# A change to a kernel

A Trainium2 kernel in Tile for eight cores. Each change is traced through the code before it is run; then its result is given, and at the end why.

## The inputs

From the reference program:

~~~python
kernel_name = 'mk_xattn_ffn_d1_seqx_r8_5ba744'
~~~

The reference program's inputs, by name, type and shape, before any split over the cores:

~~~text
x: bfloat16 [16, 256, 128]
ctx_768: bfloat16 [16, 1601, 96]
L0_xattn_Wq: bfloat16 [128, 1024]
L0_xattn_Wk: bfloat16 [96, 1024]
L0_xattn_Wv: bfloat16 [96, 1024]
L0_xattn_Wo: bfloat16 [1024, 128]
L0_xattn_bo: bfloat16 [128]
L0_ffn_router_weight: bfloat16 [32, 128]
L0_ffn_router_bias: bfloat16 [32]
L0_ffn_gate_w: bfloat16 [32, 64, 128]
L0_ffn_up_w: bfloat16 [32, 64, 128]
L0_ffn_down_w: bfloat16 [32, 128, 64]
L0_ffn_shared_gate_w: bfloat16 [128, 128]
L0_ffn_shared_up_w: bfloat16 [128, 128]
L0_ffn_shared_down_w: bfloat16 [128, 128]
~~~

## The kernel

This version passes the check below.

~~~python
from contextlib import ExitStack
from concourse import bass, mybir
from concourse.bass import MemoryType
from concourse.kernels.custom_comms.mesh import tile_mesh_allgather_device
F32 = mybir.dt.float32
F16 = mybir.dt.float16
BF16 = mybir.dt.bfloat16
ALU = mybir.AluOpType
ACTF = mybir.ActivationFunctionType
ENG = mybir.EngineType
PSUM = MemoryType.PSUM
NK = 1601
NT = 13
TAIL = NK - 12 * 128
SHIFT = 64.0
NV = 13
def input_shard_spec():
    s = ("core_a", "core_b", "hbm")
    return {"x": (s, None, None), "ctx_768": (s, None, None)}
class Background:
    def __init__(self):
        self.reset()
    def reset(self):
        self.step = 0
        self.queue = []
        self.pe = self.dve = self.act = 0
        self.credit = 140
        self.forced = False
        self.done = 0
    def add(self, name, gen, due):
        at = next((k for k, i in enumerate(self.queue) if i[3] > due), len(self.queue))
        self.queue.insert(at, [name, gen, self.step, due])
    def run_one(self, item):
        try:
            pe, dve, wait = next(item[1])
            item[2] = self.step + wait
            self.pe -= pe
            self.dve -= dve
        except StopIteration:
            self.queue.remove(item)
    def fill(self, pe, dve):
        self.pe = min(self.pe + pe, pe)
        self.dve = min(self.dve + dve, dve)
        self.act = min(self.act + self.credit, self.credit)
        while self.pe > 0 and self.dve > 0:
            item = next((i for i in self.queue if i[2] <= self.step), None)
            if item is None:
                return
            self.run_one(item)
    def finish(self, name=None):
        while True:
            last = next((i for i in self.queue if i[0] == name), None)
            if not self.queue or (name and last is None):
                return
            self.forced = True
            self.run_one(next(i for i in self.queue if i is last or not name or not i[0].startswith("post")))
            self.forced = False
def kernel(tc, ins, outs):
    nc = tc.nc
    out = outs[0]
    x_d, ctx_d = ins["x"], ins["ctx_768"]
    with ExitStack() as es:
        cp = es.enter_context(tc.tile_pool(name="const", bufs=1))
        wp = es.enter_context(tc.tile_pool(name="work", bufs=3))
        kp = es.enter_context(tc.tile_pool(name="kt", bufs=NV))
        pp = es.enter_context(tc.tile_pool(name="pt", bufs=4))
        dp = es.enter_context(tc.tile_pool(name="dr", bufs=1, space=MemoryType.DRAM))
        ps_s = es.enter_context(tc.tile_pool(name="ps_s", bufs=3, space=PSUM))
        ps_a = es.enter_context(tc.tile_pool(name="ps_a", bufs=2, space=PSUM))
        ps_m = es.enter_context(tc.tile_pool(name="ps_m", bufs=3, space=PSUM))
        es.enter_context(tc.manual_schedule(engines={ENG.PE, ENG.Activation, ENG.DVE, ENG.Pool}))
        vcopy, acopy = nc.vector.tensor_copy, nc.scalar.copy
        def mm_tile(shape, dt=F32):
            return ps_m.tile(shape, dt, tag="mm", name="mm")
        x_sb = cp.tile([128, 4, 128], BF16, name="x_sb")
        ctx_sb = cp.tile([128, 2, NT, 96], BF16, name="ctx_sb")
        wqT = cp.tile([128, 8, 128], BF16, name="wqT")
        wkT = cp.tile([128, 8, 96], BF16, name="wkT")
        wv_sb = cp.tile([96, 1024], BF16, name="wv_sb")
        wo_sb = cp.tile([128, 8, 128], BF16, name="wo_sb")
        bo_sb = cp.tile([128, 128], BF16, name="bo_sb")
        rb_sb = cp.tile([128, 32], BF16, name="rb_sb")
        rwT_sb = cp.tile([128, 1, 32], BF16, name="rwT_sb")
        gT = cp.tile([128, 17, 128], BF16, name="gT")
        uT = cp.tile([128, 17, 128], BF16, name="uT")
        dT = cp.tile([128, 17, 128], BF16, name="dT")
        d_sb = cp.tile([128, 17, 128], BF16, name="d_sb")
        ld = nc.sync.dma_start
        xv = [x_d[0, :, :].rearrange("(p j) h -> p j h", p=128), x_d[1, :, :].rearrange("(j p) h -> p j h", p=128)]
        cv = [ctx_d[b, 0:1536, :].rearrange("(p j) c -> p j c", p=128) for b in range(2)]
        ldt = nc.sync.dma_start_transpose
        ld(out=x_sb[:, 0:2, :], in_=xv[0])
        ld(out=ctx_sb[:, 0, 0:4, :], in_=cv[0][:, 0:4, :])
        ldt(out=wkT[:, 0:4, :], in_=ins["L0_xattn_Wk"][:, 0:512])
        ldt(out=wqT[:, 0:4, :], in_=ins["L0_xattn_Wq"][:, 0:512])
        ld(out=wv_sb[:], in_=ins["L0_xattn_Wv"][:, :])
        ld(out=ctx_sb[:, 0, 4:12, :], in_=cv[0][:, 4:12, :])
        ld(out=ctx_sb[0:TAIL, 0, 12, :], in_=ctx_d[0, 1536:NK, :])
        ldt(out=wkT[:, 4:8, :], in_=ins["L0_xattn_Wk"][:, 512:1024])
        ldt(out=wqT[:, 4:8, :], in_=ins["L0_xattn_Wq"][:, 512:1024])
        ld(out=x_sb[:, 2:4, :], in_=xv[1])
        ld(out=ctx_sb[:, 1, 0:12, :], in_=cv[1])
        ld(out=ctx_sb[0:TAIL, 1, 12, :], in_=ctx_d[1, 1536:NK, :])
        ldt(out=rwT_sb[:], in_=ins["L0_ffn_router_weight"][:, :])
        ld(out=bo_sb[:], in_=ins["L0_xattn_bo"][:].partition_broadcast(128))
        ld(out=rb_sb[:], in_=ins["L0_ffn_router_bias"][:].partition_broadcast(128))
        ld(out=wo_sb[:], in_=ins["L0_xattn_Wo"][:, :].rearrange("(c p) d -> p c d", p=128))
        ld(out=d_sb[:, 0:16, :].rearrange("p c (k i) -> p (c k) i", k=2),
           in_=ins["L0_ffn_down_w"][:, :, :].rearrange("e h i -> h e i"))
        ld(out=d_sb[:, 16, :], in_=ins["L0_ffn_shared_down_w"][:, :])
        for w, (routed, shared) in ((gT, ("gate_w", "shared_gate_w")), (uT, ("up_w", "shared_up_w"))):
            ldt(out=w[:, 0:16, :].rearrange("h c i -> h (c i)").unsqueeze(1),
                in_=ins["L0_ffn_" + routed][:, :, :].rearrange("e i h -> (e i) h"))
            ldt(out=w[:, 16:17, :], in_=ins["L0_ffn_" + shared][:, :])
        ldt(out=dT[:], in_=d_sb[:].rearrange("h c i -> h (c i)"))
        idb = cp.tile([128, 128], BF16, name="idb")
        idh = cp.tile([128, 128], F16, name="idh")
        idf = cp.tile([128, 128], F32, name="idf")
        warm = cp.tile([128, 512], BF16, name="warm")
        nc.vector.memset(warm[:], 0.0)
        nc.gpsimd.memset(idf[:], 0.0)
        nc.gpsimd.affine_select(out=idf[:], in_=idf[:], compare_op=ALU.not_equal, fill=1.0, base=0,
                                pattern=[[-1, 128]], channel_multiplier=1)
        nhalf = cp.tile([128, 4], F32, name="nhalf")
        nc.gpsimd.memset(nhalf[:], -0.5)
        vcopy(out=idb[:], in_=idf[:])
        vcopy(out=idh[:], in_=idf[:])
        def pe_warm(n, cols=512):
            w = ps_a.tile([128, 512], F32, name="acc", tag="acc")
            for _ in range(n):
                nc.tensor.matmul(w[:, 0:cols], warm[:, 0:128], warm[:, 0:cols], start=True, stop=True)
        pe_warm(6)
        def ln_stats(src, mv, t):
            st = wp.tile([128, 6], F32, name="st", tag="st")
            nc.vector.bn_stats(out=st[:], in_=src)
            nc.vector.bn_aggr(out=mv[:, t, :], in_=st[:])
        def ln_rstd(mv, rs, t0, t1):
            nc.vector.tensor_scalar(out=rs[:, t0:t1], in0=mv[:, t0:t1, 1], scalar1=1e-5, scalar2=None, op0=ALU.add)
            nc.gpsimd.tensor_tensor(out=rs[:, t0:t1], in0=rs[:, t0:t1], in1=nhalf[:, t0:t1], op=ALU.pow)
        def ln_apply(dst, src, mv, rs, t):
            nc.vector.tensor_scalar(out=dst, in0=src, scalar1=mv[:, t, 0:1], scalar2=rs[:, t:t + 1],
                                    op0=ALU.subtract, op1=ALU.mult)
        xn = cp.tile([128, 4, 128], F16, name="xn")
        xnT = cp.tile([128, 512], F16, name="xnT")
        mva = cp.tile([128, 4, 2], F32, name="mva")
        rsa = cp.tile([128, 4], F32, name="rsa")
        def ln1_stats(b):
            for t in (2 * b, 2 * b + 1):
                ln_stats(x_sb[:, t, :], mva, t)
            ln_rstd(mva, rsa, 2 * b, 2 * b + 2)
        def ln1_apply(b):
            for t in (2 * b, 2 * b + 1):
                ln_apply(xn[:, t, :], x_sb[:, t, :], mva, rsa, t)
        def ln1_tr(b, eng):
            pt = mm_tile([128, 256], F16)
            for i in range(2):
                nc.tensor.transpose(pt[:, i * 128:(i + 1) * 128], xn[:, 2 * b + i, :], idh[:])
            eng(out=xnT[:, b * 256:(b + 1) * 256], in_=pt[:])
        ctxT = cp.tile([97, 2, NK], BF16, name="ctxT")
        QP = cp.tile([97, 2, 16, 256], F16, name="QP")
        nc.gpsimd.memset(ctxT[96:97, 0, :], SHIFT)
        nc.gpsimd.memset(QP[96:97, 0, 0:2, :], 0.0)
        def ctx_transpose(b, j0, j1, eng):
            pt = mm_tile([96, 1024], BF16)
            for j in range(j0, j1):
                n = 128 if j < 12 else TAIL
                nc.tensor.transpose(pt[:, (j - j0) * 128:(j - j0) * 128 + n], ctx_sb[0:n, b, j, :],
                                    idb[0:n, 0:n])
            n = min(NK, j1 * 128) - j0 * 128
            eng(out=ctxT[0:96, b, j0 * 128:j0 * 128 + n], in_=pt[:, 0:n])
        Am = cp.tile([128, 16, 96], F16, name="Am")
        def a_mm(p0, p1, e1, e2):
            n = p1 - p0
            ms = [mm_tile([128, 4, 96]) for _ in range(2)]
            for p in range(p0, p1):
                for sd in range(2):
                    o = sd * 64
                    nc.tensor.matmul(ms[sd][:, p - p0, :], wqT[o:o + 64, p, :], wkT[o:o + 64, p, :],
                                     start=True, stop=True)
            av = Am[:].rearrange("c (p s) d -> c p s d", s=2)
            for sd, e in enumerate((e1, e2)):
                e(out=av[:, p0:p1, sd, :], in_=ms[sd][:, 0:n, :])
        def q_proj(b, p):
            if (b, p) == (0, 0):
                for i, eng in enumerate((acopy, vcopy)):
                    m = mm_tile([96, 256])
                    nc.tensor.matmul(m[:], Am[:, i, :], xnT[:, 0:256], start=True, stop=True)
                    eng(out=QP[0:96, b, i, :], in_=m[:])
            else:
                m = mm_tile([96, 2, 256])
                for i in range(2):
                    nc.tensor.matmul(m[:, i, :], Am[:, 2 * p + i, :], xnT[:, b * 256:(b + 1) * 256], start=True, stop=True)
                vcopy(out=QP[0:96, b, 2 * p:2 * p + 2, :], in_=m[:])
        VT = {}
        def v_alloc(b, p):
            VT[b, p] = kp.tile([128, NT, 2, 65], F16, name="vt", tag="vt")
            nc.gpsimd.memset(VT[b, p][:, :, :, 64:65], 1.0)
        def v_proj(b, p, c, eng=None):
            v = VT[b, p]
            j0, j1 = 4 * c, min(4 * c + 4, NT)
            n = 128 if c < 3 else TAIL
            m = mm_tile([128, 4, 2, 64])
            for j in range(j0, j1):
                nc.tensor.matmul(m[0:n, j - j0, :, :], ctxT[0:96, b, j * 128:j * 128 + n],
                                 wv_sb[:, p * 128:(p + 1) * 128], start=True, stop=True)
            (eng or vcopy)(out=v[0:n, j0:j1, :, 0:64], in_=m[0:n, 0:j1 - j0, :, :])
        ln1_stats(0)
        ctx_transpose(0, 0, 4, acopy)
        pe_warm(2)
        a_mm(0, 1, acopy, acopy)
        ln1_apply(0)
        ln1_tr(0, vcopy)
        v_alloc(0, 0)
        q_proj(0, 0)
        v_proj(0, 0, 0, acopy)
        pe_warm(2)
        sel = cp.tile([32, 2048], F16, name="sel")
        tiny = cp.tile([128, 32], F32, name="tiny")
        gs_t = [cp.tile([128, 8], F32, name="gs%d" % t) for t in range(4)]
        def late_consts():
            nc.gpsimd.memset(sel[:], 1.0)
            nc.gpsimd.affine_select(out=sel[:], in_=sel[:], compare_op=ALU.is_ge, fill=0.0, base=0,
                                    pattern=[[1, 2048]], channel_multiplier=-64)
            nc.gpsimd.affine_select(out=sel[:], in_=sel[:], compare_op=ALU.is_ge, fill=0.0, base=63,
                                    pattern=[[-1, 2048]], channel_multiplier=64)
            nc.gpsimd.memset(onesf[:], 1.0)
            nc.gpsimd.iota(tiny[:], pattern=[[-1, 32]], base=0, channel_multiplier=0,
                           allow_small_or_imprecise_dtypes=True)
            nc.gpsimd.tensor_scalar(out=tiny[:], in0=tiny[:], scalar1=1e-20, scalar2=0.0, op0=ALU.mult, op1=ALU.add)
            for t in range(4):
                nc.gpsimd.memset(gs_t[t][:], -3e38)
        rwT = cp.tile([128, 32], F32, name="rwT")
        xb = cp.tile([128, 4, 128], F32, name="xb")
        rbf = cp.tile([128, 32], F32, name="rbf")
        def small_prep():
            nc.gpsimd.tensor_scalar(out=rwT[:], in0=rwT_sb[:, 0, :], scalar1=0.5, scalar2=0.0, op0=ALU.mult, op1=ALU.add)
            for t in range(4):
                nc.gpsimd.tensor_tensor(out=xb[:, t, :], in0=x_sb[:, t, :], in1=bo_sb[:], op=ALU.add)
            nc.gpsimd.tensor_scalar(out=rbf[:], in0=rb_sb[:], scalar1=2.0, scalar2=1.0, op0=ALU.mult, op1=ALU.add)
        nc.gpsimd.memset(QP[96:97, 0, 2:16, :], 0.0)
        nc.gpsimd.memset(ctxT[96:97, 1, :], SHIFT)
        nc.gpsimd.memset(QP[96:97, 1, :, :], 0.0)
        bg = Background()
        def g_q(b, p):
            q_proj(b, p)
            yield 262, 598, 0
        def g_v(b, p):
            while bg.done < 8 * b + p - NV + 1:
                yield 0, 0, 1
            v_alloc(b, p)
            for c in range(4):
                v_proj(b, p, c)
                yield (264, 598, 0) if c < 3 else (66, 200, 0)
        def g_start():
            ctx_transpose(0, 4, 8, vcopy)
            yield 264, 600, 0
            v_proj(0, 0, 1)
            yield 264, 598, 0
            ctx_transpose(0, 8, 13, vcopy)
            yield 330, 700, 0
            v_proj(0, 0, 2)
            yield 264, 598, 0
            v_proj(0, 0, 3)
            yield 66, 200, 0
        def g_a(p0, p1):
            a_mm(p0, p1, vcopy, vcopy)
            yield 100 * (p1 - p0), 800, 0
        def g_b1():
            ln1_stats(1)
            yield 0, 700, 3
            ln1_apply(1)
            yield 0, 400, 1
            ln1_tr(1, vcopy)
            yield 131, 330, 0
            for j0, j1 in ((0, 4), (4, 8), (8, 12), (12, 13)):
                ctx_transpose(1, j0, j1, vcopy)
                yield 264, 598, 0
        def g_w():
            late_consts()
            small_prep()
            yield 0, 0, 8
            m = mm_tile([128, 32])
            nc.tensor.matmul(m[:], onesf[:], rwT[:], start=True, stop=True)
            nc.vector.scalar_tensor_tensor(out=rwT[:], in0=m[:], scalar=-1.0 / 128, in1=rwT[:], op0=ALU.mult, op1=ALU.add)
            yield 66, 100, 0
        OT = [cp.tile([128, 8, 128], F16, name="oT%d" % t) for t in range(4)]
        RL = cp.tile([128, 64], F32, name="RL")
        fin_a = cp.tile([128, 386], BF16, name="fin_a")
        fin_b = cp.tile([64, 256], BF16, name="fin_b")
        rl_used = [0]
        class Unit:
            def __init__(self, b, tiles, p):
                self.b, self.tiles, self.p = b, tiles, p
                self.nq = len(tiles)
                self.w = 128 * self.nq
                self.per = 2 // self.nq
                self.q0 = (tiles[0] % 2) * 128
                self.steps = [list(range(j, min(j + self.per, 12))) for j in range(0, 12, self.per)] + [[12]]
                self.acc = None
                self.sims, self.pts = {}, {}
            def rows(self, i):
                return 128 if self.steps[i][0] < 12 else TAIL
            def sim(self, i):
                if i == 0:
                    bg.finish("q%d_%d" % (self.b, self.p))
                s = ps_s.tile([128, self.per, 2, self.w], F32, name="s", tag="s")
                n = self.rows(i)
                for k, j in enumerate(self.steps[i]):
                    nc.tensor.matmul(s[0:n, k, :, :], ctxT[:, self.b, j * 128:j * 128 + n],
                                     QP[:, self.b, 2 * self.p:2 * self.p + 2, self.q0:self.q0 + self.w],
                                     start=True, stop=True)
                self.sims[i] = s
            def exp(self, i):
                n, nj = self.rows(i), len(self.steps[i])
                pt = pp.tile([128, self.per, 2, self.w], BF16, name="pt", tag="pt")
                nc.scalar.activation(out=pt[0:n, 0:nj, :, :], in_=self.sims.pop(i)[0:n, 0:nj, :, :], func=ACTF.Exp,
                                     scale=0.125)
                self.pts[i] = pt
            def av(self, i):
                if self.acc is None:
                    bg.finish("v%d_%d" % (self.b, self.p))
                    self.acc = ps_a.tile([128, 4, 128], F32, name="acc", tag="acc")
                n, pt = self.rows(i), self.pts.pop(i)
                for k, j in enumerate(self.steps[i]):
                    for h in range(2):
                        for t in range(self.nq):
                            nc.tensor.matmul(self.acc[:, h * self.nq + t, 0:65], pt[0:n, k, h, t * 128:t * 128 + 128],
                                             VT[self.b, self.p][0:n, j, h, :],
                                             start=(j == 0 and h == 0 and t == 0), stop=(j == 12),
                                             skip_group_check=True)
                if i == len(self.steps) - 1:
                    self.norm()
            def norm(self):
                bg.done += 1
                nq, ns = self.nq, 2 * self.nq
                rl = RL[:, rl_used[0]:rl_used[0] + ns]
                rl_used[0] += ns
                nc.vector.reciprocal(out=rl, in_=self.acc[:, 0:ns, 64])
                on = wp.tile([128, 2, 2, 64], F16, name="on", tag="on")
                nc.vector.tensor_tensor(
                    out=on[:, 0:nq, :, :].rearrange("q t h d -> q h t d"),
                    in0=self.acc[:, 0:ns, 0:64].rearrange("q (h t) d -> q h t d", t=nq),
                    in1=rl.rearrange("q (h t) -> q h t", t=nq).unsqueeze(3).to_broadcast([128, 2, nq, 64]),
                    op=ALU.mult)
                def g():
                    yield 0, 100, 3
                    tp = mm_tile([128, nq, 128], F16)
                    for i in range(nq):
                        nc.tensor.transpose(tp[:, i, :], on[:, i, :, :], idh[:])
                    for i, t in enumerate(self.tiles):
                        vcopy(out=OT[t][:, self.p, :], in_=tp[:, i, :])
                    yield 66 * nq, 200 * nq, 0
                bg.add("fin%d_%d" % (self.tiles[0], self.p), g(), -1)
        posts = {}
        def post_bufs(nt, key):
            n = nt * 128
            if key in posts:
                posts[key]["routed"] = 0
                return posts[key]
            posts[key] = dict(
                key=key, nt=nt, n=n, routed=0,
                x1=cp.tile([128, nt, 128], F32, name="x1" + key),
                xn2=cp.tile([128, nt, 128], F32, name="xn2" + key),
                xnTf=cp.tile([128, n], F32, name="xnTf" + key),
                xnTh=cp.tile([128, n], F16, name="xnTh" + key),
                wT=cp.tile([32, n], F16, name="wT" + key),
                hid=cp.tile([128, 17, n], F16, name="hid" + key),
                mv=cp.tile([128, 2, 2], F32, name="mv" + key),
                rs=cp.tile([128, 2], F32, name="rs" + key))
            if key != "t":
                posts[key]["wd"] = dp.tile([32, n], F16, name="wd" + key)
                posts[key]["wb"] = cp.tile([128, 16, n], F16, name="wb" + key)
            return posts[key]
        def wo_mm(y, t, c):
            nc.tensor.matmul(y, OT[t][:, c, :], wo_sb[:, c, :], start=(c == 0), stop=(c == 7))
        def x1_stats(B, i, t, y):
            nc.vector.tensor_tensor(out=B["x1"][:, i, :], in0=y, in1=xb[:, t, :], op=ALU.add)
            ln_stats(B["x1"][:, i, :], B["mv"], i)
        def x1_transpose(B):
            tp = mm_tile([128, 512])
            for i in range(B["nt"]):
                nc.tensor.transpose(tp[:, i * 128:(i + 1) * 128], B["xn2"][:, i, :], idf[:])
            return tp[:, 0:B["n"]]
        def g_wo(B, tiles):
            for i, t in enumerate(tiles):
                y = mm_tile([128, 128])
                for c in range(4):
                    wo_mm(y[:], t, c)
                yield 264, 0, 0
                for c in range(4, 8):
                    wo_mm(y[:], t, c)
                x1_stats(B, i, t, y[:])
                yield 264, 500, 0
            nt = len(tiles)
            ln_rstd(B["mv"], B["rs"], 0, nt)
            yield 0, 100, 3
            for i in range(nt):
                ln_apply(B["xn2"][:, i, :], B["x1"][:, i, :], B["mv"], B["rs"], i)
            yield 0, 200 * nt, 4
            tp = x1_transpose(B)
            vcopy(out=B["xnTh"][:], in_=tp)
            vcopy(out=B["xnTf"][:], in_=tp)
            yield 132 * nt, 400 * nt, 3
        def router_logits(B):
            lg = mm_tile([128, B["nt"], 32])
            for i in range(B["nt"]):
                nc.tensor.matmul(lg[:, i, :], B["xnTf"][:, i * 128:(i + 1) * 128], rwT[:], start=True, stop=True)
            return lg
        def router_tanh(B, lg, scale=1.0):
            th = wp.tile([128, B["nt"], 32], F32, name="rth", tag="rth")
            nc.scalar.activation(out=th[:], in_=lg[:], func=ACTF.Tanh, scale=scale)
            return th
        def router_pick(B, th, t, scale):
            nt = B["nt"]
            def tl(name, shape, dt=F32):
                return wp.tile([128] + shape, dt, name=name, tag=name)
            v = nc.vector
            sf = tl("sf", [nt, 32])
            v.tensor_tensor(out=sf[:], in0=th[:], in1=rbf[:].unsqueeze(1).to_broadcast([128, nt, 32]), op=ALU.add)
            yield
            m8 = tl("m8", [nt, 4, 8])
            for i in range(nt):
                for g in range(4):
                    v.max(out=m8[:, i, g, :], in_=sf[:, i, g * 8:(g + 1) * 8])
            yield
            g8 = tl("g8", [nt, 8])
            for i in range(nt):
                v.tensor_tensor(out=gs_t[t + i][:, 0:4], in0=m8[:, i, :, 0], in1=m8[:, i, :, 1], op=ALU.add)
            sc = tl("sc", [nt, 32])
            v.tensor_scalar(out=sc[:], in0=th[:], scalar1=1.0, scalar2=None, op0=ALU.add)
            yield
            for i in range(nt):
                v.max(out=g8[:, i, :], in_=gs_t[t + i][:])
            yield
            tm = tl("tm", [nt, 32])
            for i in range(nt):
                v.scalar_tensor_tensor(out=tm[:, i, :].rearrange("p (g e) -> p g e", g=4),
                                       in0=gs_t[t + i][:, 0:4].unsqueeze(2).to_broadcast([128, 4, 8]),
                                       scalar=g8[:, i, 1:2],
                                       in1=sf[:, i, :].rearrange("p (g e) -> p g e", g=4),
                                       op0=ALU.is_ge, op1=ALU.mult)
            yield
            v.tensor_tensor(out=tm[:], in0=tm[:], in1=tiny[:].unsqueeze(1).to_broadcast([128, nt, 32]), op=ALU.add)
            yield
            t8 = tl("t8", [nt, 8])
            for i in range(nt):
                v.max(out=t8[:, i, :], in_=tm[:, i, :])
            yield
            ws = tl("wsel", [nt, 32])
            sm = tl("sm", [nt])
            for i in range(nt):
                v.scalar_tensor_tensor(out=ws[:, i, :], in0=tm[:, i, :], scalar=t8[:, i, 3:4], in1=sc[:, i, :],
                                       op0=ALU.is_ge, op1=ALU.mult, accum_out=sm[:, i:i + 1])
            yield
            v.tensor_scalar(out=sm[:], in0=sm[:], scalar1=2e-20, scalar2=None, op0=ALU.add)
            yield
            v.reciprocal(out=sm[:], in_=sm[:])
            yield
            wh = tl("wh", [nt, 32], F16)
            for i in range(nt):
                v.tensor_scalar(out=wh[:, i, :], in0=ws[:, i, :], scalar1=sm[:, i:i + 1], scalar2=scale, op0=ALU.mult,
                                op1=ALU.mult)
            B["wh"] = wh
        def router_T(B, tp, eng):
            for i in range(B["nt"]):
                nc.tensor.transpose(tp[:, i * 128:(i + 1) * 128], B["wh"][:, i, :], idh[:])
            eng(out=B["wT"][:], in_=tp)
        def g_router(B, t):
            lg = router_logits(B)
            yield 100, 0, 1
            th = router_tanh(B, lg)
            yield 0, 0, 1
            for _ in router_pick(B, th, t, 1.25):
                yield 0, 150 * B["nt"], 1
            yield 0, 150, 3
            tp = mm_tile([32, 512], F16)
            router_T(B, tp[:, 0:B["n"]], vcopy)
            nc.sync.dma_start(out=B["wd"][:], in_=B["wT"][:])
            wv_ = B["wd"][:].rearrange("(c k) n -> k c n", k=2)
            for k in range(2):
                nc.sync.dma_start(out=B["wb"][k * 64:(k + 1) * 64, :, :], in_=wv_[k].partition_broadcast(64))
            B["routed"] = bg.step + 15
            yield 66 * B["nt"], 330, 0
        def chunk_gu(g, u, B, c):
            nc.tensor.matmul(g, gT[:, c, :], B["xnTh"][:], start=True, stop=True)
            nc.tensor.matmul(u, uT[:, c, :], B["xnTh"][:], start=True, stop=True)
        def g_chunk(B, cs):
            n, m = B["n"], len(cs)
            while bg.act < 0 and not bg.forced:
                yield 0, 0, 1
            bg.act -= 264
            gu = mm_tile([128, 2, m, n])
            for i, c in enumerate(cs):
                chunk_gu(gu[:, 0, i, :], gu[:, 1, i, :], B, c)
            yield n * m, 0, 2
            th = wp.tile([128, m, n], F32, name="th", tag="th")
            nc.scalar.activation(out=th[:], in_=gu[:, 0], func=ACTF.Tanh, scale=0.5)
            t1 = wp.tile([128, m, n], F32, name="t1", tag="t1")
            nc.vector.scalar_tensor_tensor(out=t1[:], in0=th[:], scalar=1.0, in1=gu[:, 0], op0=ALU.add, op1=ALU.mult)
            yield 0, m * n + 80, 0
            h = B["hid"][:, cs[0]:cs[0] + m, :]
            if cs == [16]:
                nc.vector.scalar_tensor_tensor(out=h, in0=t1[:], scalar=0.5, in1=gu[:, 1], op0=ALU.mult, op1=ALU.mult)
            else:
                nc.vector.tensor_tensor(out=h, in0=t1[:], in1=gu[:, 1], op=ALU.mult)
            yield 0, m * n + 80, 0
        def g_hid(B):
            while not B["routed"] or (B["routed"] > bg.step and not bg.forced):
                yield 0, 0, 1
            for c in range(0, 16, 4):
                nc.vector.tensor_tensor(out=B["hid"][:, c:c + 4, :], in0=B["hid"][:, c:c + 4, :],
                                        in1=B["wb"][:, c:c + 4, :], op=ALU.mult)
                yield 0, 2 * B["n"] + 66, 0
        def g_down(B, i, t):
            y = mm_tile([128, 128])
            for c in range(17):
                nc.tensor.matmul(y[:], B["hid"][:, c, i * 128:(i + 1) * 128], dT[:, c, :],
                                 start=(c == 0), stop=(c == 16))
                if c % 6 == 5:
                    yield 400, 0, 0
            nc.vector.tensor_tensor(out=fin_a[:, t * 128:(t + 1) * 128], in0=y[:], in1=B["x1"][:, i, :], op=ALU.add)
            yield 330, 200, 0
        def add_post(tiles, key, due):
            B = post_bufs(len(tiles), key)
            m = 256 // B["n"]
            todo = [[16]] + [list(range(c, c + m)) for c in range(0, 16, m)]
            busy = [0]
            def chunks(second):
                while todo:
                    while second and not bg.forced and any(i[0][0] == "v" for i in bg.queue):
                        yield 0, 0, 1
                    if todo:
                        busy[0] += 1
                        yield from g_chunk(B, todo.pop(0))
                        busy[0] -= 1
            def body():
                while busy[0] or todo:
                    yield 0, 0, 1
                yield from g_hid(B)
                for i, t in enumerate(tiles):
                    yield from g_down(B, i, t)
            def head():
                yield from g_wo(B, tiles)
                for second in (False, True):
                    bg.add("post" + key, chunks(second), due)
                bg.add("post" + key, body(), due)
                yield from g_router(B, tiles[0])
            bg.add("head" + key, head(), -1)
        onesf = cp.tile([128, 128], F32, name="onesf")
        def check_sums():
            cl = wp.tile([128, 64], F32, name="cl", tag="cl", bufs=1)
            bad = wp.tile([128, 1], F32, name="bad", tag="bad", bufs=1)
            nc.vector.tensor_scalar(out=cl[:], in0=RL[:], scalar1=1e-30, scalar2=1e20, op0=ALU.max, op1=ALU.min)
            nc.vector.scalar_tensor_tensor(out=cl[:], in0=cl[:], scalar=1.0, in1=RL[:], op0=ALU.mult,
                                           op1=ALU.not_equal, accum_out=bad[:])
            tot = ps_a.tile([128, 1], F32, name="acc", tag="acc")
            nc.tensor.matmul(tot[:], onesf[:], bad[:], start=True, stop=True)
            return tot
        def flag_sums(tot):
            nc.scalar.copy(out=fin_a[:, 384:386], in_=tot[:].to_broadcast([128, 2]))
        def tail_ffn(y, t):
            B = post_bufs(1, "t")
            x1 = B["x1"][:, 0, :]
            xh = wp.tile([128, 128], F16, name="xh", tag="xh", bufs=1)
            acopy(out=x1, in_=y)
            ln_stats(y, B["mv"], 0)
            ln_rstd(B["mv"], B["rs"], 0, 1)
            pe_warm(4, 256)
            tf = mm_tile([128, 128])
            nc.tensor.transpose(tf[:], x1, idf[:])
            acopy(out=B["xnTf"][:], in_=tf[:])
            pe_warm(3, 256)
            lg = router_logits(B)
            tot = check_sums()
            ln_apply(xh[:], x1, B["mv"], B["rs"], 0)
            th = router_tanh(B, lg, B["rs"][:, 0:1])
            flag_sums(tot)
            gather_a()
            pe_warm(5, 256)
            tp = mm_tile([128, 128], F16)
            nc.tensor.transpose(tp[:], xh[:], idh[:])
            vcopy(out=B["xnTh"][:], in_=tp[:])
            pick = router_pick(B, th, t, 2.5)
            G, W = {}, {}
            def gate(k):
                cs = [16] if k == 4 else list(range(4 * k, 4 * k + 4))
                m = len(cs)
                g = ps_s.tile([128, 4, 128], F32, name="s", tag="s")
                for i, c in enumerate(cs):
                    nc.tensor.matmul(g[:, i, :], gT[:, c, :], B["xnTh"][:], start=True, stop=True)
                sg = wp.tile([128, 4, 128], F16, name="sg", tag="sg", bufs=5)
                G[k] = [cs, sg, g[:, 1:2, :]]
                if k == 4:
                    up(k)
                nc.scalar.activation(out=sg[:, 0:m, :], in_=g[:, 0:m, :], func=ACTF.Silu)
            def up(k):
                if k != 4:
                    G[k][2] = ps_m.tile([128, 4, 128], F32, name="mm", tag="mm")[:]
                for i, c in enumerate(G[k][0]):
                    nc.tensor.matmul(G[k][2][:, i, :], uT[:, c, :], B["xnTh"][:], start=True, stop=True)
            def gu(k):
                gate(k)
                up(k)
            def ucopy(k):
                us = wp.tile([128, 4, 128], F16, name="us", tag="us", bufs=2)
                acopy(out=us[:], in_=G[k][2])
                G[k][2] = us[:]
            def t2(k):
                cs, sg, u = G[k]
                m = len(cs)
                nc.vector.tensor_tensor(out=B["hid"][:, cs[0]:cs[0] + m, :], in0=sg[:, 0:m, :], in1=u, op=ALU.mult)
            def wb(k):
                w = ps_s.tile([128, 4, 128], F32, name="s", tag="s")
                for i in range(4):
                    c = 4 * k + i
                    nc.tensor.matmul(w[:, i, :], sel[:, c * 128:(c + 1) * 128], B["wT"][:], start=True, stop=True)
                W[k] = wp.tile([128, 4, 128], F16, name="wbt", tag="wbt", bufs=4)
                acopy(out=W[k][:], in_=w[:])
            def hid(k, i0=0, i1=4):
                h = B["hid"][:, 4 * k + i0:4 * k + i1, :]
                nc.vector.tensor_tensor(out=h, in0=h, in1=W[k][:, i0:i1, :], op=ALU.mult)
            gate(4)
            gu(0)
            gu(1)
            ucopy(0)
            gu(2)
            ucopy(1)
            yd = ps_a.tile([64, 2, 128], F32, name="acc", tag="acc")
            for j in range(2):
                nc.tensor.matmul(yd[:, j, :], idf[:].rearrange("k (m j) -> k j m", j=2)[:, j, :], x1, start=(j == 0),
                                 stop=False, skip_group_check=True)
            gate(3)
            for _ in range(7):
                next(pick)
            t2(4)
            for _ in pick:
                pass
            tp = ps_a.tile([32, 512], F16, name="acc", tag="acc")
            router_T(B, tp[:, 0:128], vcopy)
            up(3)
            t2(0)
            def down(k):
                for c in G[k][0]:
                    h = B["hid"][:, c, :].rearrange("i (m j) -> i j m", j=2)
                    for j in range(2):
                        nc.tensor.matmul(yd[:, j, :], h[:, j, :], dT[:, c, :], start=False, stop=(c == 15),
                                         skip_group_check=True)
            wb(0)
            t2(1)
            wb(1)
            t2(2)
            hid(0)
            pe_warm(1)
            wb(2)
            down(4)
            wb(3)
            hid(1)
            t2(3)
            down(0)
            hid(2)
            hid(3, 0, 2)
            hid(3, 2, 4)
            down(1)
            down(2)
            down(3)
            acopy(out=fin_b[:], in_=yd[:].rearrange("m j h -> m (j h)"))
        every_a = cp.tile([128, 8, 386], BF16, name="every_a")
        every_b = cp.tile([64, 8, 256], BF16, name="every_b")
        ov = out[:, :, :].rearrange("(r b) (j p) h -> b j p r h", r=8, p=128, j=2)
        groups = [list(range(8))]
        def gather_a():
            tile_mesh_allgather_device(tc, every_a[:], fin_a[:], "R p f -> S p R f", replica_groups=groups)
            nc.sync.dma_start(out=out[:, :, :].rearrange("(r b) (p j) h -> b p r (j h)", r=8, p=128)[0],
                              in_=every_a[:, :, 0:256])
            nc.sync.dma_start(out=ov[1, 0], in_=every_a[:, :, 256:384])
        def gather_b():
            tile_mesh_allgather_device(tc, every_b[:], fin_b[:], "R p f -> S p R f", replica_groups=groups)
            nc.sync.dma_start(out=out[:, :, :].rearrange("(r b) (j m k) h -> b j m r (k h)", r=8, j=2, k=2)[1, 1],
                              in_=every_b[:])
        def true_max():
            zt = cp.tile([128, 97], F16, name="zt")
            nc.vector.memset(zt[:], 0.0)
            for b in range(2):
                for h in range(16):
                    for j in range(2):
                        mx = wp.tile([128, 4], F32, name="mx", tag="mx")
                        for c in range(4):
                            n = min(512, NK - 512 * c)
                            sc = ps_s.tile([128, 512], F32, name="s", tag="s")
                            nc.tensor.matmul(sc[:, 0:n], QP[0:96, b, h, j * 128:(j + 1) * 128],
                                             ctxT[0:96, b, c * 512:c * 512 + n], start=True, stop=True)
                            nc.vector.tensor_reduce(out=mx[:, c:c + 1], in_=sc[:, 0:n], op=ALU.max,
                                                    axis=mybir.AxisListType.X)
                        m1 = wp.tile([128, 1], F32, name="m1", tag="m1")
                        nc.vector.tensor_reduce(out=m1[:], in_=mx[:], op=ALU.max, axis=mybir.AxisListType.X)
                        nc.vector.tensor_scalar(out=zt[:, 96:97], in0=m1[:], scalar1=-1.0 / SHIFT, scalar2=None,
                                                op0=ALU.mult)
                        tp = mm_tile([97, 128], F16)
                        nc.tensor.transpose(tp[:], zt[:], idh[:])
                        vcopy(out=QP[96:97, b, h, j * 128:(j + 1) * 128], in_=tp[96:97, :])
        def run(guarded):
            units = [Unit(0, [0, 1], p) for p in range(8)] + [Unit(1, [2], p) for p in range(8)] + \
                    [Unit(1, [3], p) for p in range(8)]
            flat = [(u, i) for u in units for i in range(len(u.steps))]
            bg.reset()
            rl_used[0] = 0
            if guarded:
                true_max()
                bg.add("v0_0", g_v(0, 0), 1)
            else:
                bg.add("start", g_start(), 1)
                bg.add("a1", g_a(1, 4), 8)
                bg.add("a2", g_a(4, 8), 40)
                bg.add("b1", g_b1(), 70)
                bg.add("w", g_w(), 90)
                for p in range(8):
                    if p:
                        bg.add("q0_%d" % p, g_q(0, p), 13 * p - 3)
                    bg.add("q1_%d" % p, g_q(1, p), 102 + 7 * p - 3)
            for p in range(8):
                if p:
                    bg.add("v0_%d" % p, g_v(0, p), 13 * p - 3)
                bg.add("v1_%d" % p, g_v(1, p), 104 + 7 * p - 2)
            flat[0][0].sim(0)
            flat[1][0].sim(1)
            if not guarded:
                pe_warm(2)
            late = None
            for s, (u, i) in enumerate(flat):
                bg.step = s
                ui = units.index(u)
                if ui == 8 and i == 5:
                    bg.finish("fin0_7")
                    add_post([0, 1], "b0", 110)
                if ui == 16 and i == 5:
                    bg.finish("fin2_7")
                    add_post([2], "b1a", 170)
                u.exp(i)
                if s + 2 < len(flat):
                    flat[s + 2][0].sim(flat[s + 2][1])
                if late:
                    late[0].av(late[1])
                bg.fill(*((165, 440) if u.b == 0 else (300, 480 if ui < 12 else 650)))
                late = (u, i)
            bg.finish()
            v, k = late
            quick = wp.tile([128, 1], F32, name="quick", tag="quick", bufs=1)
            nc.scalar.activation(out=quick[:], in_=nhalf[:, 0:1], func=ACTF.Silu)
            v.av(k)
            yw = mm_tile([128, 128])
            nc.tensor.matmul(yw[:], idb[:], x_sb[:, 3, :], start=True, stop=False)
            nc.tensor.matmul(yw[:], idb[:], bo_sb[:], start=False, stop=False)
            for c in range(7):
                nc.tensor.matmul(yw[:], OT[3][:, c, :], wo_sb[:, c, :], start=False, stop=False)
            bg.finish()
            nc.tensor.matmul(yw[:], OT[3][:, 7, :], wo_sb[:, 7, :], start=False, stop=True)
            tail_ffn(yw[:], 3)
            gather_b()
        run(False)
        unsafe = cp.tile([1, 1], mybir.dt.int32, name="unsafe")
        nc.vector.tensor_reduce(out=unsafe[:], in_=every_a[0:1, :, 384], op=ALU.max, axis=mybir.AxisListType.X)
        rv = nc.values_load(unsafe[0:1, 0:1], min_val=0, max_val=1 << 20)
        with tc.If(rv > 0, preferred_fallthrough_block=False):
            run(True)
~~~

## The check

Each version is built for the chip and then run in the instruction-level simulator with its race detector on. The run must end, and the outputs must be finite and agree with the reference within bounds. A version can fail by a data race, a semaphore race, a deadlock, NaN or inf, wrong values, a read of memory that it has not written, or a refusal by the build. The simulator fills memory that was never written with NaN and refuses most reads of bytes that still belong to an earlier tile. Tile gives a tile its slot at its first write; tiles of one tag take their slots in the order in which the code first writes them, while other ready work may be reordered; a deadlock over slots is found when the kernel is built.

## Change 1, to the kernel above

~~~diff
--- before.py
+++ after.py
@@ -472,7 +472,7 @@
             yield 0, 0, 1
             for _ in router_pick(B, th, t, 1.25):
                 yield 0, 150 * B["nt"], 1
-            yield 0, 150, 3
+            yield 0, 150, 5
             tp = mm_tile([32, 512], F16)
             router_T(B, tp[:, 0:B["n"]], vcopy)
             nc.sync.dma_start(out=B["wd"][:], in_=B["wT"][:])
@@ -710,12 +710,12 @@
             else:
                 bg.add("start", g_start(), 1)
                 bg.add("a1", g_a(1, 4), 8)
-                bg.add("a2", g_a(4, 8), 40)
+                bg.add("a2", g_a(4, 8), 30)
                 bg.add("b1", g_b1(), 70)
                 bg.add("w", g_w(), 90)
                 for p in range(8):
                     if p:
-                        bg.add("q0_%d" % p, g_q(0, p), 13 * p - 3)
+                        bg.add("q0_%d" % p, g_q(0, p), 13 * p - 6)
                     bg.add("q1_%d" % p, g_q(1, p), 102 + 7 * p - 3)
             for p in range(8):
                 if p:
~~~

### Trace

1. Hunks in order.
 - `g_router`: the wait after `router_pick` grows from 3 steps to 5. It shifts the issue of `tp` (PSUM tag `mm`), `B["wT"]`, `B["wd"]` and `B["wb"]`.
 - `a2`: due goes from 40 to 30. It places `a_mm(4, 8)`, which writes `Am[:, 8:16, :]`.
 - `q0_p`: due goes from `13 * p - 3` to `13 * p - 6`. It places `q_proj(0, p)`, which reads `Am[:, 2p:2p+2, :]` and writes `QP[0:96, 0, 2p:2p+2, :]`.
 No shape, pool size or operand changes.

2. The router wait. The generator does `yield 0, 150, 5`, and `run_one` sets `item[2] = self.step + wait`. The transposes read `B["wh"]`, set at the end of `router_pick`; the DMAs and `B["routed"] = bg.step + 15` follow in the same generator. Can `g_hid` pass before `wb` is written? Its loop `while not B["routed"] or ...` holds it until that assignment, which stands after the two `wb` DMAs. `finish` also runs the head, since its due of -1 stands ahead of the posts. The wait costs time only, and this closes.

3. The `a2` move. New dues for `q0_p`: p=1: 7, p=2: 20, p=3: 33, p=4: 46, p=5: 59, p=6: 72, p=7: 85. `add` inserts an item before the first with a larger due, so the queue is sorted by due. `q0_4`, the first reader of `Am[:, 8:10, :]`, is at 46 and `a2` is at 30. `a2` has one body before its yield, so it is entirely issued before `q0_4` is reached by either `fill` or `finish`. The first reader in batch 1 is `q1_4` at 127. This closes.

4. The `q0` move against `a1`. The line `bg.add("a1", g_a(1, 4), 8)` is unchanged. Before, `q0_1` was due 10, behind 8; now it is due 7. Is the queue order now start(1), `q0_1`(7), `a1`(8), `v0_1`(10)? `add` computes `next((k for k, i in enumerate(self.queue) if i[3] > due), ...)`; with due 7 the first larger item is `a1` at 8, so `q0_1` goes in front of `a1`. The order is confirmed.

5. Could `fill` still pick `a1` first? It picks the first item with `i[2] <= self.step`. All items are added after `bg.reset()` with step 0, so all are ready, and `start` yields only waits of 0. Budgets for unit 0 are 165 and 440.
 - Step 0: transpose 4..7, leaving pe -99, dve -160.
 - Step 1: pe 66, dve 280; V chunk 1, leaving -198, -318.
 - Step 2: pe -33, nothing.
 - Step 3: pe 132, dve 440; transpose 8..12, leaving -198, -260.
 - Step 4: pe -33, nothing.
 - Step 5: pe 132, dve 440; V chunk 2, leaving -132, -158.
 - Step 6: pe 33, dve 282; V chunk 3, leaving -33, 82.
 - Step 7: pe 132, dve 440; `start` ends by StopIteration and is removed, then `q0_1` is chosen.
 `bg.finish("q0_1")`, called by unit 1's `sim(0)` at s = 11, comes later and would use the same order.

6. What has been written to `Am` by step 7? Only `a_mm(0, 1, acopy, acopy)`, whose `e(out=av[:, p0:p1, sd, :], ...)` covers `Am[:, 0:2, :]`. `q_proj(0, 1)` takes the else branch and issues `nc.tensor.matmul(m[:, i, :], Am[:, 2 * p + i, :], ...)`, reading `Am[:, 2, :]` and `Am[:, 3, :]`. Their writer is `a_mm(1, 4, ...)` in `a1`, issued after. Could Tile's dependencies put the writer first? They follow the order in which the code issues accesses: a later write becomes a write after this read. With PE and DVE under `manual_schedule`, nothing reverses that. `Am` comes from a `bufs=1` pool and has no other writer, no memset. The bytes are unwritten.

7. Consequence. The stationary operand holds the NaN fill, so if the read went through, `m` and `QP[0:96, 0, 2:4, :]` would take NaN and unit 1's scores with them. `q0_1` is not repeated after `a1`, so nothing repairs it. The guarded run calls `true_max` on the same `QP` and reissues no `q_proj` either.

8. Other places. `q0_2` at 20 and `q0_3` at 33 stand behind `a1` at 8. `q0_p` needs `xnT[:, 0:256]`, written by `ln1_tr(0, vcopy)` before the loop. Both close.

9. Weighing. One fault is found, and it holds on every schedule: the `q0_1` matmul reads `Am[:, 2:4, :]` before any writer. The unwritten read is met first, before any NaN in `QP` or the outputs. The forecast is failure by a read of never-written memory, with NaN as the close alternative name.

Verdict before the run: it reads memory that it has not written, or goes out of bounds (chance of passing: 3 in 100).

### Result

The version read memory that it had not written, or went out of bounds.

~~~text
concourse.bass_interp.WorkerFailure: Worker process crashed during simulation: 1 (exit code 1), 2 (exit code 1), 3 (exit code 1), 4 (exit code 1), 5 (exit code 1), 6 (exit code 1), 7 (exit code 1), 8 (exit code 1)
Worker 1 raised RuntimeError: Attempt to read data for sbuf tensor Am_183 (id: 30) accessed memory that's uninitialized
(The other workers' errors are in this exception's `raised`, and on stderr.)
~~~

## Trying a fix

Steps 4, 5 and 6 found this fault: worker 1's uninitialized sbuf tensor Am_183 is the kernel's `Am`, which `q0_1` (due 7) reads before `a1` (due 8). The repair must restore that order; due 6 for `a1` keeps every line of the change.

~~~diff
--- before.py
+++ after.py
@@ -710,5 +710,5 @@
             else:
                 bg.add("start", g_start(), 1)
-                bg.add("a1", g_a(1, 4), 8)
+                bg.add("a1", g_a(1, 4), 6)
                 bg.add("a2", g_a(4, 8), 30)
                 bg.add("b1", g_b1(), 70)
~~~

The queue becomes start (1), `a1` (6), `q0_1` (7), `v0_1` (10), so `Am[:, 2:8, :]` is written before units 1 to 3 read it, under `fill` and `finish` alike; `a2` at 30 still precedes `q0_4` at 46. No tile is added. What remains is the longer router wait, which may shift which `mm` tiles are held together and bring out a slot deadlock that the first fault hid. That risk looks small. Chance of passing: 90 in 100.

The patched version passed the check.

The pass confirms that `a1` ahead of `q0_1` leaves no unwritten read and that no deadlock or race appears; the patched version was not run on a chip. The patch cures the fault and adds only the order that the data needs. It gives up no part of the change: the longer router wait, `a2` at 30 and the other moved dues stay. No run tested those hunks singly. One reason given in the try was wrong: a deadlock over slots is found when the kernel is built, and change 1, with the same router wait, was built and reached the simulator, so its fault could not have hidden such a deadlock.

## Why change 1 failed

Two rules decide: among ready items `fill` issues in the queue's order by due, and Tile takes dependencies from accesses as the code issues them, so a later write cannot feed an earlier read. Before the change the dues 8 for `a1` and 10 for `q0_1` protected these lines. A chip would be harmed too (not run): the matmul would use whatever bytes lay in `Am`.

The trace in hindsight. The forecast was right. Step 4 decided it by comparing due 7 with due 8 under `add`. Step 5's budgets recount correctly, and step 6 named the unwritten slices. Its words "no other writer" hold only for `Am[:, 2:4, :]` and the rest of what `a1` writes, since `a_mm(0, 1, ...)` writes `Am[:, 0:2, :]` and `a2` writes `Am[:, 8:16, :]`. The patched version keeps the longer router wait, `a2` at 30 and the `q0` dues, so it bears out the closings in steps 2, 3 and 8 in the simulator. No second fault was named; the NaN in step 7 was given as a consequence.

To carry over. When a change edits the due numbers of a priority queue that fixes issue order, recompute the numbers for each producer and its first consumer, and check that the producer is still issued first, by its place in the queue and by any waits it yields. Here `a1` at 8 had to be checked against `q0_1` at 7, and `a2` at 30 against `q0_4` at 46.
